# A change to a kernel

A Trainium2 kernel in raw Bass. Each change is traced through the code before it is run; then its result is given, and at the end why.

## The inputs

From the reference program:

~~~python
kernel_name = 'mk_flamingo_gated_d1_seqx_r8_5731e6'
~~~

The reference program's inputs, by name, type and shape:

~~~text
x: float32 [8, 256, 256]
ctx_2048: float32 [8, 64, 256]
itok_Sx4_0_63: int32 [256, 4]
g_xattn: float32 [1]
g_ffn: float32 [1]
L0_xattn_desc_router: float32 [64, 256]
L0_xattn_W_q: float32 [256, 256]
L0_xattn_b_q: float32 [256]
L0_ffn_gate_w: float32 [256, 8]
L0_ffn_gate_b: float32 [8]
L0_ffn_fc1_w: float32 [8, 256, 1024]
L0_ffn_fc1_b: float32 [8, 1024]
L0_ffn_fc2_w: float32 [8, 1024, 256]
L0_ffn_fc2_b: float32 [8, 256]
L0_ffn_alpha: float32 [8]
~~~

## The kernel

This version passes the check below. Parts that the changes do not touch are left out, as marked.

~~~python
from contextlib import ExitStack
import concourse.bass as bass
from concourse import mybir
ALU = mybir.AluOpType
ACT = mybir.ActivationFunctionType
AX = mybir.AxisListType
F32 = mybir.dt.float32
F16 = mybir.dt.float16
I32 = mybir.dt.int32
U32 = mybir.dt.uint32
P = 128
X_SCALE = 16.0
W_SCALE = 128.0
H_SCALE = 16.0
MASKED = -1.0e30
EPS = 1e-5
class Count:
    def __init__(self):
        self.n = 0
    def up(self, by=1):
        self.n += by
        return self.n
def flamingo_block(nc, x, ctx_sets, token_sets, g_xattn, g_ffn, desc, w_q, b_q, gate_w, gate_b,
                   fc1_w, fc1_b, fc2_w, fc2_b, alpha, out):
    B, S, D = x.shape
    NS = ctx_sets.shape[1]
    KSET = token_sets.shape[1]
    E, _, F = fc1_w.shape
    T = B * S
    NT = T // P
    GT = 4
    NG = NT // GT
    KC = D // P
    FC = F // P
    HALVES = S // P
    CAP = T + P
    TILES = (2 * T - E) // P + E
    SPARE = TILES - 2 * T // P
    W_COMB = D
    W_TOK = W_COMB + E
    ROW = W_TOK + 1
    NU = 2 * E
    NSTAGE = 4
    NX = 4
    UNROLL = 8
    LOOPS = (TILES - NX) // UNROLL
# ... lines 47 to 49 left out
    xsort = nc.dram_tensor("xsort", [E * CAP + SPARE * P, ROW], I32, kind="Internal").ap()
    with ExitStack() as stack:
        def sb(name, shape, dt=F32):
            return stack.enter_context(nc.sbuf_tensor(name, shape, dt))
        def sem(name):
            return stack.enter_context(nc.semaphore(name))
# ... lines 56 to 65 left out
        xn = sb("xn", [P, GT, D])
        xn1 = w2lo[:, E - 1].rearrange("p f d -> p (f d)").bitcast(F32).rearrange("p (t d) -> p t d", t=GT)
        xnT = sb("xnT", [P, 2, 2, KC, P])
        rows = sb("rows", [P, 2, GT, ROW], I32)
        early = rows[:, :, :, :].rearrange("p g t w -> p (g t w)").bitcast(F32)
        wq_sb = early[:, 0:2 * D].rearrange("p (c d) -> p c d", c=KC)
        bq_bc = early[:, 2 * D:3 * D].rearrange("p (c q) -> p c q", c=KC)
# ... lines 73 to 75 left out
        ctx_sb = ctx_buf[0:NS, :, :]
        descT = sb("descT", [P, KC, NS])
# ... lines 78 to 81 left out
        gcol = sb("gcol", [P, 2])
        tg = sb("tg", [P, 2])
        tg_gelu = sb("tg_gelu", [P, 2])
        gw_sb = sb("gw_sb", [P, KC, E])
        gb_bc = sb("gb_bc", [P, E])
        alpha_bc = sb("alpha_bc", [P, E])
        b2_sb = sb("b2_sb", [E, D])
        bias_cols = sb("bias_cols", [P, E * FC + KC])
        b1T = bias_cols[:, 0:E * FC].rearrange("p (e f) -> p e f", e=E)
        bq_col = bias_cols[:, E * FC:E * FC + KC]
        ident = sb("ident", [P, P])
        ident16 = sb("ident16", [P, P], F16)
        ones = sb("ones", [P, P])
        before = sb("before", [P, P])
# ... lines 96 to 104 left out
        rstd1 = sb("rstd1", [P, NT])
        shift1 = sb("shift1", [P, NT])
        mv2 = sb("mv2", [P, NT, 2])
        rstd2 = sb("rstd2", [P, NT])
        shift2 = sb("shift2", [P, NT])
# ... lines 110 to 149 left out
        te_i = sb("te_i", [1, TILES], I32)
# ... lines 151 to 163 left out
        bank = [stack.enter_context(nc.psum_tensor(f"bank{i}", [P, 512], F32)) for i in range(8)]
        x_in = [sem(f"x_in{g}") for g in range(NG)]
        small_in = sem("small_in")
        small2_in = sem("small2_in")
        ctx_in = sem("ctx_in")
        w_in = [sem(f"w_in{s}") for s in range(NSTAGE)]
        w_hi = sem("w_hi")
        w_lo = sem("w_lo")
# ... lines 172 to 175 left out
        gates_ready = sem("gates_ready")
        descT_ps = sem("descT_ps")
        descT_sb = sem("descT_sb")
        proj_ps = sem("proj_ps")
        proj_ready = sem("proj_ready")
        stats1 = sem("stats1")
        stats2 = sem("stats2")
        ln1 = sem("ln1")
        xn1_done = sem("xn1_done")
        tr1_ps = sem("tr1_ps")
# ... lines 186 to 196 left out
        xn2_done = sem("xn2_done")
        tr2_ps = sem("tr2_ps")
        hi_ready = sem("hi_ready")
        row_ready = sem("row_ready")
# ... lines 201 to 206 left out
        rank_read = sem("rank_read")
# ... lines 208 to 233 left out
        add_started = sem("add_started")
        added = sem("added")
        NSMALL, NSMALL2 = 5, 6
        def unit_parts(u):
            e = u // 2
            if u % 2 == 0:
                return w1hi[:, e].rearrange("p k f -> p (k f)"), w1lo[:, e].rearrange("p k f -> p (k f)")
            return w2hi[:, e].rearrange("p k f -> p (k f)"), w2lo[:, e].rearrange("p k f -> p (k f)")
        STEPS = NG + 3
        UNITS = [1, 2, 2, 2, 2, 2, 1]
        LATE = [2, 2, 0, 0]
        unit_at = [sum(UNITS[:s]) for s in range(STEPS + 1)]
        late_at = [unit_at[-1] + sum(LATE[:i]) for i in range(NX + 1)]
        assert late_at[-1] == NU and all(late_at[i] >= min(2 * (i + 1), NU) for i in range(NX))
# ... lines 248 to 258 left out
        def _(sp):
            def load_unit(u):
                e, s = u // 2, stage_of[u]
                if before_in[u] is not None:
                    sp.wait_ge(w_hi, before_in[u] + 1)
                    sp.wait_ge(w_lo, before_in[u] + 1)
                if u % 2 == 0:
                    src = fc1_w[e].rearrange("(k p) f -> p k f", p=P)
                    dst = stage_buf[s].rearrange("p (k f) -> p k f", k=KC)
                else:
                    src = fc2_w[e].rearrange("(k p) d -> p k d", p=P)
                    dst = stage_buf[s].rearrange("p (k d) -> p k d", k=FC)
                sp.dma_start(dst, src).then_inc(w_in[s], 16)
            for g in range(NG):
                sp.dma_start(xs[:, g * GT:(g + 1) * GT, :], xt[:, g * GT:(g + 1) * GT, :]).then_inc(x_in[g], 16)
            sp.wait_ge(small_in, 16 * NSMALL)
            sp.wait_ge(small2_in, 16 * NSMALL2)
            for u in range(NSTAGE):
                load_unit(u)
            sp.wait_ge(pool_const, 3)
            for k in range(SPARE):
                sp.dma_start(xsort[E * CAP + k * P:E * CAP + (k + 1) * P, :], pad_row[:, :]).then_inc(spare_out, 16)
            sp.dma_start(out[T:T + P, :], pad_row[:, 0:D].bitcast(F32)).then_inc(pad_out_init, 16)
            for u in range(NSTAGE, unit_at[-1]):
                load_unit(u)
            sp.wait_ge(pads_ready, 1)
            for e in range(E):
                at = sp.value_load(pad_at[0:1, e:e + 1], min_val=e * CAP, max_val=e * CAP + T)
                sp.dma_start(xsort[bass.ds(at, P), :], pad_row[:, :]).then_inc(pads_out, 16)
            def load_tile(i, s):
                row = sp.value_load(tr_i[0:1, bass.ds(i, 1)], min_val=0, max_val=E * CAP + (SPARE - 1) * P)
                sp.dma_start(xg[:, s, :], xsort[bass.ds(row, P), :]).then_inc(xg_in[s], 16)
            sp.wait_ge(table_ready, 1)
            for r in range(2):
                sp.wait_ge(scattered[r], 16 * 4 * GT)
            sp.wait_ge(spare_out, 16 * SPARE)
            sp.wait_ge(pads_out, 16 * E)
            for i in range(NX):
                load_tile(i, i)
            for u in range(unit_at[-1], NU):
                load_unit(u)
            with sp.Fori(1, TILES // NX) as m:
                for s in range(NX):
                    sp.wait_ge(cur_ready, m * NX + (s + 1 - NX))
                    load_tile(m * NX + s, s)
            for i in range(TILES // NX * NX, TILES):
                sp.wait_ge(cur_ready, i - NX + 1)
                load_tile(i, i % NX)
        @block.tensor
        def _(pe):
            pe.wait_ge(small_in, 16 * NSMALL)
            pe.wait_ge(pool_const, 1)
            for c in range(KC):
                mm = pe.transpose(bank[2][:, c * NS:(c + 1) * NS], desc_sb[:, c * P:(c + 1) * P], ident[0:NS, 0:NS])
            mm.then_inc(descT_ps, 1)
            nb = E * FC + KC
            pe.transpose(bank[4][:, 0:nb], bias_rows[:, :], ident[0:nb, 0:nb]).then_inc(b1T_ps, 1)
            pe.wait_ge(descT_sb, 1)
            for k in range(KC):
                for c in range(KC):
                    pe.matmul(bank[3][:, k * NS:(k + 1) * NS], wq_sb[:, c, k * P:(k + 1) * P], descT[:, c, :],
                              start=(c == 0), stop=(c == KC - 1))
            for c in range(KC):
                mm = pe.matmul(bank[3][:, 2 * NS:3 * NS], bq_bc[:, c, :], descT[:, c, :],
                               start=(c == 0), stop=(c == KC - 1))
            mm.then_inc(proj_ps, 1)
            def transposed_pairs(ln, g, rows_in, done_sem, ps_sem, rhs, n, put):
                base = pair_at[(ln, g)]
                def products(j):
                    pe.wait_ge(tr_pairs, base + j + 1)
                    for t in range(2):
                        q = 2 * j + t
                        for k in range(KC):
                            mm = pe.matmul(put[:, q * n:(q + 1) * n], xnT[:, (base + j) % 2, t, k, :], rhs[:, k, :],
                                           start=(k == 0), stop=(k == KC - 1))
                    mm.then_inc(pair_used, 1)
                for j in range(2):
                    pe.wait_ge(done_sem, g * GT + 2 * j + 2)
                    if base + j >= 2:
                        pe.wait_ge(tr_pairs, base + j - 1)
                    for t in range(2):
                        for k in range(KC):
                            mm = pe.transpose(bank[(base + j) % 2][:, (t * KC + k) * P:(t * KC + k + 1) * P],
                                              rows_in[:, 2 * j + t, k * P:(k + 1) * P], ident[:, :])
                    mm.then_inc(ps_sem, 1)
                products(0)
                products(1)
            def scores(g):
                if g == 0:
                    pe.wait_ge(proj_ready, 1)
                if g >= 2:
                    pe.wait_ge(scores_read, g - 1)
                transposed_pairs(1, g, xn1, xn1_done, tr1_ps, proj, NS, bank[2 + g % 2])
            def attention(g):
                pe.wait_ge(wset_ready, g + 1)
                if g == 0:
                    pe.wait_ge(b1T_sb, 1)
                if g >= 3:
                    pe.wait_ge(combT_sb, g - 2)
                for t in range(GT):
                    mm = pe.transpose(bank[4][0:NS, t * P:(t + 1) * P], wsum[:, t, :], ident[:, :])
                mm.then_inc(wT_ps, 1)
                pe.wait_ge(wT_sb, g + 1)
                if g == 0:
                    pe.wait_ge(ctx_in, 16)
                for j in range(2):
                    if g == 1:
                        pe.wait_ge(x1_ready, j + 1)
                    if g == 2:
                        pe.wait_ge(x1_ready, 2 + j + 1)
                    if g >= 3:
                        pe.wait_ge(init_ready, 2 * (g - 3) + j + 1)
                    for t in range(2):
                        q = 2 * j + t
                        mm = pe.matmul(bank[5 + j][:, t * D:(t + 1) * D], wT[:, q, :],
                                       ctx_sb[:, (g * GT + q) // HALVES, :], start=True, stop=True)
                    mm.then_inc(attn_ps, 1)
            def logits(g):
                if g >= 1:
                    pe.wait_ge(rank_read, g)
                if g == 0:
                    pe.wait_ge(small2_in, 16 * NSMALL2)
                transposed_pairs(2, g, xn, xn2_done, tr2_ps, gw_sb, E, bank[7])
            def ranks(g):
                pe.wait_ge(picks_ready, g + 1)
                if g == NG - 1:
                    pe.matmul(bank[7][:, GT * E:(GT + 1) * E], ones[:, :], earlier[:, NT, :],
                              start=True, stop=True).then_inc(count_ps, 1)
                tiles = slice(g * GT, (g + 1) * GT)
                pe.matmul(bank[7][:, 0:GT * E], before[:, :], picks[:, tiles, :].rearrange("p t e -> p (t e)"),
                          start=True, stop=False)
                pe.matmul(bank[7][:, 0:GT * E], ones[:, :], earlier[:, tiles, :].rearrange("p t e -> p (t e)"),
                          start=False, stop=True).then_inc(rank_ps, 1)
            def bias2(g):
                pe.wait_ge(comb_ready, g + 1)
                pe.wait_ge(wT_sb, min(g + 3, NG))
                for t in range(GT):
                    mm = pe.transpose(bank[4][0:E, t * P:(t + 1) * P], comb[:, g % 2, t, :], ident[:, :])
                mm.then_inc(combT_ps, 1)
                pe.wait_ge(combT_sb, g + 1)
                for j in range(2):
                    pe.wait_ge(x1_ready, 2 * min(g + 2, NG - 1) + j + 1)
                    if g + 2 >= NG:
                        pe.wait_ge(init_ready, 2 * (g - 1) + j + 1)
                    for t in range(2):
                        mm = pe.matmul(bank[5 + j][:, t * D:(t + 1) * D], combT[:, 2 * j + t, :], b2_sb[:, :],
                                       start=True, stop=True)
                    mm.then_inc(b2_ps, 1)
            scores(0)
            for s in range(STEPS):
                if 0 <= s - 1 < NG:
                    attention(s - 1)
                if 0 <= s - 2 < NG:
                    logits(s - 2)
                if s + 1 < NG:
                    scores(s + 1)
                if 0 <= s - 3 < NG:
                    bias2(s - 3)
                if 0 <= s - 2 < NG:
                    ranks(s - 2)
            def transpose_tile(i, s):
                pe.wait_ge(xg_in[s % NX], i // NX * 16 + 16 if isinstance(i, int) else (i - s % NX) * (16 // NX) + 16)
                if not (isinstance(i, int) and i < 2):
                    pe.wait_ge(xT_sb, i - 1)
                part = xg[:, s % NX, 0:D].bitcast(F16)
                tb = bank[6 + s % 2][:, 0:D].bitcast(F16)
                for q in range(2 * KC):
                    mm = pe.transpose(tb[:, q * P:(q + 1) * P], part[:, q * P:(q + 1) * P], ident16[:, :])
                mm.then_inc(xT_ps, 1)
            def fc1_operands(c, e):
                return [[w[:, bass.ds(e, 1), k, c * P:(c + 1) * P].rearrange("p a f -> p (a f)")
                         for w in (w1hi, w1lo)] for k in range(KC)]
            def fc2_operands(c, e):
                return [w[:, bass.ds(e, 1), c, :].rearrange("p a d -> p (a d)") for w in (w2hi, w2lo)]
# ... lines 433 to 446 left out
            def fc2(i, s, c, ws):
                yb = bank[4 + s % 2][:, 0:D]
                if c == 0 and not (isinstance(i, int) and i < 2):
                    pe.wait_ge(y_ready, i - 1)
                if c % (FC // 2) == 0:
                    pe.wait_ge(lo_done, i * 2 + (c // (FC // 2) + 1))
                hp = hhi[s % 2][:, c * P:(c + 1) * P]
                lp = hlo[s % 2][:, c * P:(c + 1) * P]
                for n, (h, w) in enumerate(((hp, ws[0]), (hp, ws[1]), (lp, ws[0]))):
                    mm = pe.matmul(yb, h, w, start=(c == 0 and n == 0), stop=(c == FC - 1 and n == 2))
                if c == FC - 1:
                    mm.then_inc(y_ps, 1)
            def expert_of(i):
                return pe.value_load(te_i[0:1, bass.ds(i, 1)], min_val=0, max_val=E - 1)
            def tile(i, s, e, e1, e2, nxt=True):
                for c in range(FC):
                    back, e_b, c_b = (2, e2, c + FC // 2) if c < FC // 2 else (1, e1, c - FC // 2)
                    w1 = fc1_operands(c, e) if e is not None else None
                    w2 = fc2_operands(c_b, e_b) if e_b is not None else None
                    if w1:
                        for k in range(KC):
                            for w in w1[k]:
                                pe.lower_ap(w, for_matmul_weights=True)
                    if w2:
                        for w in w2:
                            pe.lower_ap(w)
                    if w1:
                        fc1(i, s, c, w1)
                    if w2:
                        fc2(i - back, s + NX - back, c_b, w2)
                    if c == 2 and nxt:
                        transpose_tile(i + 1, s + 1)
            pe.wait_ge(table_ready, 1)
            pe.wait_ge(b2_ps, 2 * NG)
            pe.wait_ge(init_ready, 2 * NG)
            transpose_tile(0, 0)
            e2, e1 = None, None
            for i in range(NX):
                e = expert_of(i)
                pe.wait_ge(w_hi, min(2 * (i + 1), NU))
                pe.wait_ge(w_lo, min(2 * (i + 1), NU))
                tile(i, i, e, e1, e2)
                e2, e1 = e1, e
            pe.wait_ge(w_hi, NU)
            pe.wait_ge(w_lo, NU)
            with pe.Fori(0, LOOPS) as m:
                e2, e1 = expert_of(m * UNROLL + (NX - 2)), expert_of(m * UNROLL + (NX - 1))
                for s in range(UNROLL):
                    i = m * UNROLL + (NX + s)
                    e = expert_of(i)
                    tile(i, s % NX, e, e1, e2)
                    e2, e1 = e1, e
            tail = NX + LOOPS * UNROLL
            e2, e1 = expert_of(tail - 2), expert_of(tail - 1)
            for i in range(tail, TILES + 2):
                e = expert_of(i) if i < TILES else None
                tile(i, i % NX, e, e1, e2, nxt=(i < TILES - 1))
                e2, e1 = e1, e
        @block.scalar
        def _(act):
            for dst, src in (
# ... lines 508 to 511 left out
                (itok[:, :, :], token_sets.rearrange("(h p) k -> p h k", p=P)),
            ):
                act.dma_start(dst, src).then_inc(small_in, 16)
            for dst, src in (
                (gcol[:, 0:1], g_xattn.rearrange("(a b) -> a b", a=1).to_broadcast([P, 1])),
                (gcol[:, 1:2], g_ffn.rearrange("(a b) -> a b", a=1).to_broadcast([P, 1])),
                (gw_sb[:, :, :], gate_w.rearrange("(c p) e -> p c e", p=P)),
                (gb_bc[:, :], gate_b.rearrange("(a e) -> a e", a=1).to_broadcast([P, E])),
                (alpha_bc[:, :], alpha.rearrange("(a e) -> a e", a=1).to_broadcast([P, E])),
                (b2_sb[:, :], fc2_b[:, :]),
            ):
                act.dma_start(dst, src).then_inc(small2_in, 16)
            act.dma_start(ctx_sb[:, :, :], ctx_sets.rearrange("b n d -> n b d")).then_inc(ctx_in, 16)
            def normalise(ln, g, dst, rstd, shift, done_sem, ps_sem):
                for t in range(GT):
                    n = g * GT + t
                    act.activation(dst[:, t, :], xs[:, n, :], ACT.Identity, bias=shift[:, n:n + 1],
                                   scale=rstd[:, n:n + 1]).then_inc(done_sem, 1)
                for j in range(2):
                    u = pair_at[(ln, g)] + j
                    act.wait_ge(ps_sem, 2 * g + j + 1)
                    if u >= 2:
                        act.wait_ge(pair_used, u - 1)
                    act.activation(xnT[:, u % 2, :, :, :].rearrange("p t k q -> p (t k q)"), bank[u % 2][:, :],
                                   ACT.Copy).then_inc(tr_pairs, 1)
            def norm1(g):
                act.wait_ge(ln1, g + 1)
                if g >= 1:
                    act.wait_ge(tr1_ps, 2 * g)
                normalise(1, g, xn1, rstd1, shift1, xn1_done, tr1_ps)
            def norm2(g):
                act.wait_ge(ln2, g + 1)
                if g >= 1:
                    act.wait_ge(tr2_ps, 2 * g)
                    act.wait_ge(row_ready, g)
                normalise(2, g, xn, rstd2, shift2, xn2_done, tr2_ps)
            def rows_hi(g):
                act.wait_ge(xn2_done, (g + 1) * GT)
                if g >= 2:
                    act.wait_ge(scattered[g % 2], 16 * 2 * GT)
                act.activation(rows[:, g % 2, :, 0:P].bitcast(F16), xn[:, :, :], ACT.Copy).then_inc(hi_ready, 1)
            def weights_hi(u):
                act.wait_ge(w_in[stage_of[u]], 16 * nth_in[u])
                if u == NU - 4:
                    act.wait_ge(w_lo, u)
                act.activation(unit_parts(u)[0], stage_buf[stage_of[u]], ACT.Copy, scale=W_SCALE).then_inc(w_hi, 1)
            def store_rows(g):
                act.wait_ge(init_ready, 2 * (g + 1))
                act.dma_start(out_t[:, g * GT:(g + 1) * GT, :], xs[:, g * GT:(g + 1) * GT, :]).then_inc(out_init, 16)
            norm1(0)
            act.wait_ge(small2_in, 16 * NSMALL2)
            act.activation(tg[:, :], gcol[:, :], ACT.Tanh).then_inc(gates_ready, 1)
            for s in range(STEPS):
                if s < NG:
                    act.wait_ge(diff_ready, s + 1)
                    act.activation(ediff[:, s % 2, :], diff[:, s % 2, :], ACT.Exp).then_inc(exp_ready, 1)
                if 0 <= s - 1 < NG:
                    act.wait_ge(wT_ps, s)
                    act.activation(wT[:, :, :].rearrange("n t p -> n (t p)"), bank[4][0:NS, :], ACT.Copy).then_inc(wT_sb, 1)
                if 0 <= s - 2 < NG:
                    norm2(s - 2)
                if s + 1 < NG:
                    norm1(s + 1)
                if 0 <= s - 2 < NG:
                    rows_hi(s - 2)
                if 0 <= s - 3 < NG:
                    act.wait_ge(combT_ps, s - 2)
                    act.activation(combT[:, :, :].rearrange("e t p -> e (t p)"), bank[4][0:E, :], ACT.Copy).then_inc(combT_sb, 1)
                units = list(range(unit_at[s], unit_at[s + 1]))
                weights_hi(units[0])
                if 0 <= s - 2 < NG:
                    act.wait_ge(gdiff_ready, s - 1)
                    act.activation(gediff[:, s % 2, :], gdiff[:, s % 2, :], ACT.Exp).then_inc(gexp_ready, 1)
                for u in units[1:]:
                    weights_hi(u)
                if 0 <= s - 4 < NG:
                    store_rows(s - 4)
            store_rows(NG - 1)
            act.activation(tg_gelu[:, :], gcol[:, :], ACT.Gelu)
            def gelu(i, s, half):
                if half == 0:
                    act.wait_ge(b1_ready, i + 1)
                act.wait_ge(fc1_ps, i * 2 + (half + 1))
                if not (isinstance(i, int) and i < 2):
                    act.wait_ge(lo_done, i * 2 + (half - 3))
                for c in range(FC // 2):
                    f = half * (FC // 2) + c
                    op = act.activation(h32[s % 2][:, f * P:(f + 1) * P],
                                        bank[2 * (s % 2) + half][:, c * P:(c + 1) * P], ACT.Gelu,
                                        bias=b1cur[:, s % NX, f:f + 1], scale=1.0 / (X_SCALE * W_SCALE))
                op.then_inc(gelu_done, 1)
            def weigh(i, s):
                act.wait_ge(cur_ready, i + 1)
                act.wait_ge(y_ps, i + 1)
                if not (isinstance(i, int) and i < 2):
                    act.wait_ge(added, i * 16 - 16)
                act.activation(y_sb[:, s % 2, :], bank[4 + s % 2][:, 0:D], ACT.Copy,
                               scale=wcur[:, s % NX:s % NX + 1]).then_inc(y_ready, 1)
            act.wait_ge(out_init, 16 * NG)
            def tile(i, s, first=False):
                gelu(i, s, 0)
                if not first:
                    weigh(i - 2, s + NX - 2)
                gelu(i, s, 1)
# ... lines 616 to 627 left out
        def _(v):
            done = Count()
            def row_stats(g, tiles, mv, stats_done):
                for t in tiles:
                    v.bn_stats(stats[:, g * GT + t, :], xs[:, g * GT + t, :]).then_inc(vec_step, 1)
                v.wait_ge(vec_step, done.up(len(tiles)))
                for t in tiles:
                    v.bn_aggr(mv[:, g * GT + t, :], stats[:, g * GT + t, :]).then_inc(stats_done, 1)
            def norm1_stats(g):
                v.wait_ge(x_in[g], 16)
                row_stats(g, range(GT), mv1, stats1)
            v.memset(ones[:, :], 1.0).then_inc(vec_step, 1)
            v.memset(earlier[:, 0, :], 0.0)
            v.wait_ge(vec_step, done.up())
            norm1_stats(0)
            v.wait_ge(small_in, 16 * NSMALL)
            v.wait_ge(pool_const, 3)
            v.wait_ge(b1T_ps, 1)
            v.tensor_copy(bias_cols[:, :], bank[4][:, 0:E * FC + KC]).then_inc(b1T_sb, 1)
            v.wait_ge(b1T_sb, 1)
            for c in range(KC):
                v.tensor_scalar(bq_bc[:, c, :], ones[:, :], bq_col[:, c:c + 1], None, ALU.mult)
            v.wait_ge(descT_ps, 1)
            v.tensor_copy(descT[:, :, :].rearrange("p c n -> p (c n)"), bank[2][:, 0:KC * NS]).then_inc(descT_sb, 1)
            v.tensor_copy(itok_f[:, :, :], itok[:, :, :]).then_inc(vec_step, 1)
            v.tensor_copy(iota64[:, :], iota_i[:, :]).then_inc(vec_step, 1)
            v.tensor_copy(iota_t[:, :], iota_ti[:, :]).then_inc(vec_step, 1)
            v.tensor_copy(ident16[:, :], ident[:, :]).then_inc(vec_step, 1)
            v.wait_ge(vec_step, done.up(4))
            v.tensor_scalar(region[:, :], iota64[:, 0:E], float(CAP), None, ALU.mult).then_inc(vec_step, 1)
            for h in range(HALVES):
                v.tensor_scalar(maskbias[:, h, :], iota64[:, :], itok_f[:, h, 0:1], None, ALU.is_equal).then_inc(vec_step, 1)
            v.wait_ge(vec_step, done.up(3))
            for k in range(1, KSET):
# ... lines 662 to 664 left out
                v.wait_ge(vec_step, done.up(HALVES))
            v.tensor_scalar(maskbias[:, :, :], maskbias[:, :, :], -MASKED, MASKED, ALU.mult, ALU.add).then_inc(vec_step, 1)
            v.wait_ge(vec_step, done.up())
            v.wait_ge(proj_ps, 1)
            for h in range(HALVES):
                v.scalar_tensor_tensor(out=maskbias[:, h, :], in0=bank[3][:, 2 * NS:3 * NS], scalar=D ** -0.5,
                                       in1=maskbias[:, h, :], op0=ALU.mult, op1=ALU.add).then_inc(vec_step, 1)
            v.tensor_copy(proj[:, :, :].rearrange("p c n -> p (c n)"), bank[3][:, 0:KC * NS]).then_inc(proj_ready, 1)
            v.wait_ge(vec_step, done.up(HALVES))
# ... lines 674 to 688 left out
            def softmax_pair(e2, den_, pair, gate):
                v.tensor_scalar(den_[:, :], e2, 1.0, None, ALU.add).then_inc(vec_step, 1)
                v.wait_ge(vec_step, done.up())
                v.reciprocal(den_[:, :], den_[:, :]).then_inc(vec_step, 1)
                v.wait_ge(vec_step, done.up())
                v.tensor_scalar(pair[:, :, 0], den_[:, :], gate, None, ALU.mult).then_inc(vec_step, 1)
                v.wait_ge(vec_step, done.up())
                v.tensor_tensor(pair[:, :, 1], e2, pair[:, :, 0], ALU.mult).then_inc(vec_step, 1)
                v.wait_ge(vec_step, done.up())
# ... lines 698 to 714 left out
            def add_attention(g):
                for j in range(2):
                    v.wait_ge(attn_ps, 2 * g + j + 1)
                    pair = xs[:, g * GT + 2 * j:g * GT + 2 * j + 2, :].rearrange("p t d -> p (t d)")
                    v.tensor_tensor(pair, bank[5 + j][:, :], pair, ALU.add).then_inc(x1_ready, 1)
                    v.wait_ge(x1_ready, 2 * g + j + 1)
                    row_stats(g, range(2 * j, 2 * j + 2), mv2, stats2)
# ... lines 722 to 765 left out
            def slots(g):
# ... lines 767 to 770 left out
                for k in range(2):
                    v.tensor_tensor(oh_tmp[:, :, k, :], onehot[:, :, k, :], rank[:, :, :], ALU.mult).then_inc(vec_step, 1)
                v.wait_ge(vec_step, done.up(2))
                v.tensor_reduce(slot_f[:, :, :].rearrange("p t k -> p (t k)"),
# ... lines 775 to 782 left out
            def start_output(g):
                for j in range(2):
                    v.wait_ge(b2_ps, 2 * g + j + 1)
                    v.wait_ge(xn2_done, (g + 1) * GT)
                    pair = xs[:, g * GT + 2 * j:g * GT + 2 * j + 2, :].rearrange("p t d -> p (t d)")
                    v.tensor_tensor(pair, bank[5 + j][:, :], pair, ALU.add).then_inc(init_ready, 1)
            def weights_lo(u):
                v.wait_ge(w_hi, u + 1)
                hi, lo = unit_parts(u)
                v.scalar_tensor_tensor(out=lo, in0=stage_buf[stage_of[u]], scalar=W_SCALE, in1=hi,
                                       op0=ALU.mult, op1=ALU.subtract).then_inc(w_lo, 1)
            def table():
                v.wait_ge(count_ps, 1)
                v.tensor_copy(cnt[:, :], bank[7][:, GT * E:(GT + 1) * E]).then_inc(vec_step, 1)
                v.wait_ge(vec_step, done.up())
                v.tensor_tensor(pad_at[:, :], cnt[0:1, :], region[0:1, :], ALU.add).then_inc(pads_ready, 1)
                v.tensor_scalar(cnt_i[:, :], cnt[:, :], float(P - 1), None, ALU.add).then_inc(vec_step, 1)
                v.wait_ge(vec_step, done.up())
                v.tensor_single_scalar(tl_i[:, :], cnt_i[:, :], 7, op=ALU.logical_shift_right).then_inc(vec_step, 1)
                v.wait_ge(vec_step, done.up())
                v.tensor_scalar(tl[:, :], tl_i[:, :], 1.0, None, ALU.max).then_inc(vec_step, 1)
                v.wait_ge(vec_step, done.up())
                v.tensor_tensor_scan(ctl[:, :], ones[:, 0:E], tl[:, :], 0.0, ALU.mult, ALU.add).then_inc(vec_step, 1)
                v.wait_ge(vec_step, done.up())
                v.tensor_tensor(over[:, :, :], ctl[0:1, :].unsqueeze(1).to_broadcast([1, TILES, E]),
                                iota_t[:, :].unsqueeze(2).to_broadcast([1, TILES, E]), ALU.is_le).then_inc(vec_step, 1)
                v.wait_ge(vec_step, done.up())
                v.tensor_tensor(over2[:, :, :], over[:, :, :], tl[0:1, :].unsqueeze(1).to_broadcast([1, TILES, E]),
                                ALU.mult).then_inc(vec_step, 1)
                v.tensor_reduce(te_f[:, :], over[:, :, :], AX.X, ALU.add).then_inc(vec_step, 1)
                v.wait_ge(vec_step, done.up(2))
                v.tensor_reduce(tc_f[:, :], over2[:, :, :], AX.X, ALU.add).then_inc(vec_step, 1)
                v.tensor_scalar(te_i[:, :], te_f[:, :], float(E - 1), None, ALU.min).then_inc(vec_step, 1)
                v.wait_ge(vec_step, done.up(2))
                v.tensor_tensor(tc_f[:, :], iota_t[:, :], tc_f[:, :], ALU.subtract).then_inc(vec_step, 1)
                v.wait_ge(vec_step, done.up())
                v.tensor_scalar(tc_f[:, :], tc_f[:, :], float(P), None, ALU.mult).then_inc(vec_step, 1)
                v.wait_ge(vec_step, done.up())
                v.scalar_tensor_tensor(out=tr_i[:, :], in0=te_f[:, :], scalar=float(CAP), in1=tc_f[:, :],
                                       op0=ALU.mult, op1=ALU.add).then_inc(table_ready, 1)
# ... lines 823 to 845 left out
            def expert_of(i):
                return v.value_load(te_i[0:1, bass.ds(i, 1)], min_val=0, max_val=E - 1)
            def fetch(i, s, e):
                v.wait_ge(xT_ps, i + 1)
                if not (isinstance(i, int) and i < 2):
                    v.wait_ge(fc1_ps, i * 2 - 2)
                v.tensor_copy(xT[:, s % 2, :, :, :].rearrange("p a k q -> p (a k q)"),
                              bank[6 + s % 2][:, 0:D].bitcast(F16)).then_inc(xT_sb, 1)
                if not (isinstance(i, int) and i < NX):
                    v.wait_ge(gelu_done, i * 2 + (2 - 2 * NX))
                v.tensor_copy(b1cur[:, s % NX, :], b1T[:, bass.ds(e, 1), :].rearrange("p a f -> p (a f)")).then_inc(b1_ready, 1)
            def keep(i, s, e):
                if not (isinstance(i, int) and i < NX):
                    v.wait_ge(added, i * 16 + (16 - 16 * NX))
                v.tensor_copy(wcur[:, s % NX:s % NX + 1], xg[:, s % NX, bass.ds(e + W_COMB, 1)].bitcast(F32))
                v.tensor_copy(tokcur[:, s % NX:s % NX + 1], xg[:, s % NX, W_TOK:ROW].bitcast(U32)).then_inc(cur_ready, 1)
            def split(i, s, half):
                c = slice(half * (F // 2), (half + 1) * (F // 2))
                v.wait_ge(gelu_done, i * 2 + (half + 1))
                if not (isinstance(i, int) and i < 2):
                    v.wait_ge(y_ps, i - 1)
                v.tensor_scalar(hhi[s % 2][:, c], h32[s % 2][:, c], H_SCALE, None, ALU.mult).then_inc(hi_done, 1)
                v.wait_ge(hi_done, i * 2 + (half + 1))
                v.scalar_tensor_tensor(out=hlo[s % 2][:, c], in0=h32[s % 2][:, c], scalar=H_SCALE,
                                       in1=hhi[s % 2][:, c], op0=ALU.mult, op1=ALU.subtract).then_inc(lo_done, 1)
            def tile(i, s, e, e1, nxt=True, first=False):
                if nxt:
                    fetch(i + 1, s + 1, e)
                if not first:
                    keep(i - 1, s + NX - 1, e1)
                split(i, s, 0)
                split(i, s, 1)
# ... lines 878 to 896 left out
        def _(pool):
# ... lines 898 to 908 left out
            pool.iota(iota_i[:, :], pattern=[[1, NS]], base=0, channel_multiplier=0)
            pool.iota(iota_ti[:, :], pattern=[[1, TILES]], base=0, channel_multiplier=0).then_inc(pool_const, 1)
            pool.iota(pad_row[:, W_TOK:ROW], pattern=[[0, 1]], base=T, channel_multiplier=1).then_inc(pool_const, 1)
            def rstd_shift(mv, rstd, shift, g, scale, stats_done, ln_done):
                r = slice(g * GT, (g + 1) * GT)
                pool.wait_ge(stats_done, (g + 1) * GT)
                pool.tensor_scalar(rstd[:, r], mv[:, r, 1], EPS, scale ** -2, ALU.add, ALU.mult).then_inc(pool_step, 1)
                pool.tensor_scalar(shift[:, r], mv[:, r, 0], -1.0, None, ALU.mult).then_inc(pool_step, 1)
                pool.wait_ge(pool_step, step.up(2))
                pool.tensor_tensor(rstd[:, r], rstd[:, r], neg_half[:, :], ALU.pow).then_inc(pool_step, 1)
                pool.wait_ge(pool_step, step.up())
                pool.tensor_tensor(shift[:, r], shift[:, r], rstd[:, r], ALU.mult).then_inc(ln_done, 1)
            def rows_lo(g):
                if g >= 2:
                    pool.wait_ge(scattered[g % 2], 16 * 2 * GT)
                pool.wait_ge(hi_ready, g + 1)
                for t in range(GT):
                    pool.iota(rows[:, g % 2, t, W_TOK:ROW], pattern=[[0, 1]], base=(g * GT + t) * P,
                              channel_multiplier=1)
                pool.tensor_tensor(rows[:, g % 2, :, P:2 * P].bitcast(F16), xn[:, :, :],
                                   rows[:, g % 2, :, 0:P].bitcast(F16), ALU.subtract).then_inc(row_ready, 1)
            def scatter(g):
                pool.wait_ge(slots_ready, g + 1)
                pool.wait_ge(row_ready, g + 1)
                for t in range(GT):
                    for k in range(2):
                        pool.indirect_dma_start(
                            out=xsort[:, :], out_offset=bass.IndirectOffsetOnAxis(ap=slot_i[:, g, t, k:k + 1], axis=0),
                            in_=rows[:, g % 2, t, :], in_offset=None).then_inc(scattered[g % 2], 16)
            rstd_shift(mv1, rstd1, shift1, 0, 1.0, stats1, ln1)
            rstd_shift(mv1, rstd1, shift1, 1, 1.0, stats1, ln1)
# ... lines 940 to 947 left out
            def add_tile(i, s):
                pool.wait_ge(y_ready, i + 1)
                if not (isinstance(i, int) and i == 0):
                    pool.wait_ge(added, i * 16)
                pool.sem_inc(add_started, 1)
                pool.indirect_dma_start(
                    out=out[:, :], out_offset=bass.IndirectOffsetOnAxis(ap=tokcur[:, s:s + 1], axis=0),
                    in_=y_sb[:, s % 2, :], in_offset=None, compute_op=ALU.add).then_inc(added, 16)
# ... lines 956 to 965 left out
_INS = ['x', 'ctx_2048', 'itok_Sx4_0_63', 'g_xattn', 'g_ffn', 'L0_xattn_desc_router', 'L0_xattn_W_q',
        'L0_xattn_b_q', 'L0_ffn_gate_w', 'L0_ffn_gate_b', 'L0_ffn_fc1_w', 'L0_ffn_fc1_b', 'L0_ffn_fc2_w',
        'L0_ffn_fc2_b', 'L0_ffn_alpha']
def kernel(**inputs):
# ... lines 970 to 975 left out
    for name in _INS:
        a = _np.ascontiguousarray(inputs[name])
        arrays[f"in_{name}_dram"] = a
        args.append(nc.dram_tensor(f"in_{name}_dram", a.shape, _mybir.dt.from_np(a.dtype), kind="ExternalInput").ap())
    shape = inputs['x'].shape
    tokens = shape[0] * shape[1]
    out = nc.dram_tensor("out_dram", [tokens + 128, shape[2]], _mybir.dt.float32, kind="ExternalOutput").ap()
# ... lines 983 to 986 left out
~~~

## The check

Each version is built for the chip and then run in the instruction-level simulator with its race detector on. The run must end, and the outputs must be finite and agree with the reference within bounds. A version can fail by a data race, a semaphore race, a deadlock, NaN or inf, wrong values, a read of memory that it has not written, or a refusal by the build. The simulator fills memory that was never written with NaN and refuses most reads of bytes that still belong to an earlier tile. The race detector takes semaphore waits and drains, with what follows from them, as order. Queue order serves between TensorE's matmuls and transposes, except in the row-tile case below; on another engine it does not order a compute instruction's write after an earlier compute instruction's read, whatever the distance. It also counts as data races, when nothing orders them, two engines on one PSUM bank and 32-partition quadrant, reads included; two matmuls from different row tiles of one tiling mode into one bank and quadrant; and two Pool instructions in which different Q7 cores both read or both write the same 16 partitions, the cores being counted from each operand's start partition. A wait on an engine's compute instruction covers its earlier compute instructions. Most reads of SBUF or PSUM bytes last written under another tensor's name are refused, padding included.

## Change 1, to the kernel above

~~~diff
--- before.py
+++ after.py
@@ -176,6 +176,7 @@
         gates_ready = sem("gates_ready")
         descT_ps = sem("descT_ps")
         descT_sb = sem("descT_sb")
+        bq_ready = sem("bq_ready")
         proj_ps = sem("proj_ps")
         proj_ready = sem("proj_ready")
         stats1 = sem("stats1")
@@ -234,6 +235,7 @@
         add_started = sem("add_started")
         added = sem("added")
         NSMALL, NSMALL2 = 5, 6
+        xn2_of = [xn] * (NG - 1) + [xn1]
         def unit_parts(u):
             e = u // 2
             if u % 2 == 0:
@@ -241,7 +243,7 @@
             return w2hi[:, e].rearrange("p k f -> p (k f)"), w2lo[:, e].rearrange("p k f -> p (k f)")
         STEPS = NG + 3
         UNITS = [1, 2, 2, 2, 2, 2, 1]
-        LATE = [2, 2, 0, 0]
+        LATE = [0, 1, 1, 2]
         unit_at = [sum(UNITS[:s]) for s in range(STEPS + 1)]
         late_at = [unit_at[-1] + sum(LATE[:i]) for i in range(NX + 1)]
         assert late_at[-1] == NU and all(late_at[i] >= min(2 * (i + 1), NU) for i in range(NX))
@@ -269,8 +271,22 @@
                     src = fc2_w[e].rearrange("(k p) d -> p k d", p=P)
                     dst = stage_buf[s].rearrange("p (k d) -> p k d", k=FC)
                 sp.dma_start(dst, src).then_inc(w_in[s], 16)
-            for g in range(NG):
+            def load_tokens(g):
                 sp.dma_start(xs[:, g * GT:(g + 1) * GT, :], xt[:, g * GT:(g + 1) * GT, :]).then_inc(x_in[g], 16)
+            load_tokens(0)
+            for dst, src in (
+                (gcol[:, 0:1], g_xattn.rearrange("(a b) -> a b", a=1).to_broadcast([P, 1])),
+                (gcol[:, 1:2], g_ffn.rearrange("(a b) -> a b", a=1).to_broadcast([P, 1])),
+                (gw_sb[:, :, :], gate_w.rearrange("(c p) e -> p c e", p=P)),
+                (gb_bc[:, :], gate_b.rearrange("(a e) -> a e", a=1).to_broadcast([P, E])),
+                (alpha_bc[:, :], alpha.rearrange("(a e) -> a e", a=1).to_broadcast([P, E])),
+                (b2_sb[:, :], fc2_b[:, :]),
+            ):
+                sp.dma_start(dst, src).then_inc(small2_in, 16)
+            load_tokens(1)
+            sp.dma_start(ctx_sb[:, :, :], ctx_sets.rearrange("b n d -> n b d")).then_inc(ctx_in, 16)
+            load_tokens(2)
+            load_tokens(3)
             sp.wait_ge(small_in, 16 * NSMALL)
             sp.wait_ge(small2_in, 16 * NSMALL2)
             for u in range(NSTAGE):
@@ -318,6 +334,7 @@
                 for c in range(KC):
                     pe.matmul(bank[3][:, k * NS:(k + 1) * NS], wq_sb[:, c, k * P:(k + 1) * P], descT[:, c, :],
                               start=(c == 0), stop=(c == KC - 1))
+            pe.wait_ge(bq_ready, 1)
             for c in range(KC):
                 mm = pe.matmul(bank[3][:, 2 * NS:3 * NS], bq_bc[:, c, :], descT[:, c, :],
                                start=(c == 0), stop=(c == KC - 1))
@@ -341,11 +358,11 @@
                             mm = pe.transpose(bank[(base + j) % 2][:, (t * KC + k) * P:(t * KC + k + 1) * P],
                                               rows_in[:, 2 * j + t, k * P:(k + 1) * P], ident[:, :])
                     mm.then_inc(ps_sem, 1)
+                if ln == 1 and g == 0:
+                    pe.wait_ge(proj_ready, 1)
                 products(0)
                 products(1)
             def scores(g):
-                if g == 0:
-                    pe.wait_ge(proj_ready, 1)
                 if g >= 2:
                     pe.wait_ge(scores_read, g - 1)
                 transposed_pairs(1, g, xn1, xn1_done, tr1_ps, proj, NS, bank[2 + g % 2])
@@ -378,7 +395,7 @@
                     pe.wait_ge(rank_read, g)
                 if g == 0:
                     pe.wait_ge(small2_in, 16 * NSMALL2)
-                transposed_pairs(2, g, xn, xn2_done, tr2_ps, gw_sb, E, bank[7])
+                transposed_pairs(2, g, xn2_of[g], xn2_done, tr2_ps, gw_sb, E, bank[7])
             def ranks(g):
                 pe.wait_ge(picks_ready, g + 1)
                 if g == NG - 1:
@@ -408,14 +425,18 @@
             for s in range(STEPS):
                 if 0 <= s - 1 < NG:
                     attention(s - 1)
-                if 0 <= s - 2 < NG:
+                if 0 <= s - 2 < NG - 1:
                     logits(s - 2)
                 if s + 1 < NG:
                     scores(s + 1)
+                if s == NG + 1:
+                    ranks(NG - 1)
                 if 0 <= s - 3 < NG:
                     bias2(s - 3)
-                if 0 <= s - 2 < NG:
+                if 0 <= s - 2 < NG - 1:
                     ranks(s - 2)
+                if s == NG:
+                    logits(NG - 1)
             def transpose_tile(i, s):
                 pe.wait_ge(xg_in[s % NX], i // NX * 16 + 16 if isinstance(i, int) else (i - s % NX) * (16 // NX) + 16)
                 if not (isinstance(i, int) and i < 2):
@@ -456,8 +477,10 @@
                     mm = pe.matmul(yb, h, w, start=(c == 0 and n == 0), stop=(c == FC - 1 and n == 2))
                 if c == FC - 1:
                     mm.then_inc(y_ps, 1)
-            def expert_of(i):
-                return pe.value_load(te_i[0:1, bass.ds(i, 1)], min_val=0, max_val=E - 1)
+            def experts(i, n):
+                return nc.values_load_multi_w_load_instructions(
+                    te_i[0:1, bass.ds(i, n)], engines=[mybir.EngineType.PE], min_val=0, max_val=E - 1,
+                    skip_runtime_bounds_check_because="table() keeps the experts within 0 .. E - 1")[1]
             def tile(i, s, e, e1, e2, nxt=True):
                 for c in range(FC):
                     back, e_b, c_b = (2, e2, c + FC // 2) if c < FC // 2 else (1, e1, c - FC // 2)
@@ -480,28 +503,21 @@
             pe.wait_ge(b2_ps, 2 * NG)
             pe.wait_ge(init_ready, 2 * NG)
             transpose_tile(0, 0)
-            e2, e1 = None, None
+            es = [None, None, *experts(0, NX)]
             for i in range(NX):
-                e = expert_of(i)
-                pe.wait_ge(w_hi, min(2 * (i + 1), NU))
-                pe.wait_ge(w_lo, min(2 * (i + 1), NU))
-                tile(i, i, e, e1, e2)
-                e2, e1 = e1, e
+                pe.wait_ge(w_hi, 2 * (i + 1))
+                pe.wait_ge(w_lo, 2 * (i + 1))
+                tile(i, i, es[i + 2], es[i + 1], es[i])
             pe.wait_ge(w_hi, NU)
             pe.wait_ge(w_lo, NU)
             with pe.Fori(0, LOOPS) as m:
-                e2, e1 = expert_of(m * UNROLL + (NX - 2)), expert_of(m * UNROLL + (NX - 1))
+                es = experts(m * UNROLL + (NX - 2), UNROLL + 2)
                 for s in range(UNROLL):
-                    i = m * UNROLL + (NX + s)
-                    e = expert_of(i)
-                    tile(i, s % NX, e, e1, e2)
-                    e2, e1 = e1, e
+                    tile(m * UNROLL + (NX + s), s % NX, es[s + 2], es[s + 1], es[s])
             tail = NX + LOOPS * UNROLL
-            e2, e1 = expert_of(tail - 2), expert_of(tail - 1)
+            es = [*experts(tail - 2, TILES - tail + 2), None, None]
             for i in range(tail, TILES + 2):
-                e = expert_of(i) if i < TILES else None
-                tile(i, i % NX, e, e1, e2, nxt=(i < TILES - 1))
-                e2, e1 = e1, e
+                tile(i, i % NX, es[i - tail + 2], es[i - tail + 1], es[i - tail], nxt=(i < TILES - 1))
         @block.scalar
         def _(act):
             for dst, src in (
@@ -512,16 +528,6 @@
                 (itok[:, :, :], token_sets.rearrange("(h p) k -> p h k", p=P)),
             ):
                 act.dma_start(dst, src).then_inc(small_in, 16)
-            for dst, src in (
-                (gcol[:, 0:1], g_xattn.rearrange("(a b) -> a b", a=1).to_broadcast([P, 1])),
-                (gcol[:, 1:2], g_ffn.rearrange("(a b) -> a b", a=1).to_broadcast([P, 1])),
-                (gw_sb[:, :, :], gate_w.rearrange("(c p) e -> p c e", p=P)),
-                (gb_bc[:, :], gate_b.rearrange("(a e) -> a e", a=1).to_broadcast([P, E])),
-                (alpha_bc[:, :], alpha.rearrange("(a e) -> a e", a=1).to_broadcast([P, E])),
-                (b2_sb[:, :], fc2_b[:, :]),
-            ):
-                act.dma_start(dst, src).then_inc(small2_in, 16)
-            act.dma_start(ctx_sb[:, :, :], ctx_sets.rearrange("b n d -> n b d")).then_inc(ctx_in, 16)
             def normalise(ln, g, dst, rstd, shift, done_sem, ps_sem):
                 for t in range(GT):
                     n = g * GT + t
@@ -541,15 +547,17 @@
                 normalise(1, g, xn1, rstd1, shift1, xn1_done, tr1_ps)
             def norm2(g):
                 act.wait_ge(ln2, g + 1)
-                if g >= 1:
+                if g == NG - 1:
+                    act.wait_ge(tr1_ps, 2 * NG)
+                elif g >= 1:
                     act.wait_ge(tr2_ps, 2 * g)
                     act.wait_ge(row_ready, g)
-                normalise(2, g, xn, rstd2, shift2, xn2_done, tr2_ps)
+                normalise(2, g, xn2_of[g], rstd2, shift2, xn2_done, tr2_ps)
             def rows_hi(g):
                 act.wait_ge(xn2_done, (g + 1) * GT)
                 if g >= 2:
                     act.wait_ge(scattered[g % 2], 16 * 2 * GT)
-                act.activation(rows[:, g % 2, :, 0:P].bitcast(F16), xn[:, :, :], ACT.Copy).then_inc(hi_ready, 1)
+                act.activation(rows[:, g % 2, :, 0:P].bitcast(F16), xn2_of[g][:, :, :], ACT.Copy).then_inc(hi_ready, 1)
             def weights_hi(u):
                 act.wait_ge(w_in[stage_of[u]], 16 * nth_in[u])
                 if u == NU - 4:
@@ -568,7 +576,7 @@
                 if 0 <= s - 1 < NG:
                     act.wait_ge(wT_ps, s)
                     act.activation(wT[:, :, :].rearrange("n t p -> n (t p)"), bank[4][0:NS, :], ACT.Copy).then_inc(wT_sb, 1)
-                if 0 <= s - 2 < NG:
+                if 0 <= s - 2 < NG - 1:
                     norm2(s - 2)
                 if s + 1 < NG:
                     norm1(s + 1)
@@ -577,6 +585,8 @@
                 if 0 <= s - 3 < NG:
                     act.wait_ge(combT_ps, s - 2)
                     act.activation(combT[:, :, :].rearrange("e t p -> e (t p)"), bank[4][0:E, :], ACT.Copy).then_inc(combT_sb, 1)
+                if s == NG:
+                    norm2(NG - 1)
                 units = list(range(unit_at[s], unit_at[s + 1]))
                 weights_hi(units[0])
                 if 0 <= s - 2 < NG:
@@ -642,13 +652,14 @@
             norm1_stats(0)
             v.wait_ge(small_in, 16 * NSMALL)
             v.wait_ge(pool_const, 3)
+            v.wait_ge(descT_ps, 1)
+            v.tensor_copy(descT[:, :, :].rearrange("p c n -> p (c n)"), bank[2][:, 0:KC * NS]).then_inc(descT_sb, 1)
             v.wait_ge(b1T_ps, 1)
             v.tensor_copy(bias_cols[:, :], bank[4][:, 0:E * FC + KC]).then_inc(b1T_sb, 1)
             v.wait_ge(b1T_sb, 1)
             for c in range(KC):
-                v.tensor_scalar(bq_bc[:, c, :], ones[:, :], bq_col[:, c:c + 1], None, ALU.mult)
-            v.wait_ge(descT_ps, 1)
-            v.tensor_copy(descT[:, :, :].rearrange("p c n -> p (c n)"), bank[2][:, 0:KC * NS]).then_inc(descT_sb, 1)
+                op = v.tensor_scalar(bq_bc[:, c, :], ones[:, :], bq_col[:, c:c + 1], None, ALU.mult)
+            op.then_inc(bq_ready, 1)
             v.tensor_copy(itok_f[:, :, :], itok[:, :, :]).then_inc(vec_step, 1)
             v.tensor_copy(iota64[:, :], iota_i[:, :]).then_inc(vec_step, 1)
             v.tensor_copy(iota_t[:, :], iota_ti[:, :]).then_inc(vec_step, 1)
@@ -788,6 +799,8 @@
                     v.tensor_tensor(pair, bank[5 + j][:, :], pair, ALU.add).then_inc(init_ready, 1)
             def weights_lo(u):
                 v.wait_ge(w_hi, u + 1)
+                if u == NU - 1:
+                    v.wait_ge(row_ready, NG)
                 hi, lo = unit_parts(u)
                 v.scalar_tensor_tensor(out=lo, in0=stage_buf[stage_of[u]], scalar=W_SCALE, in1=hi,
                                        op0=ALU.mult, op1=ALU.subtract).then_inc(w_lo, 1)
@@ -925,7 +938,7 @@
                 for t in range(GT):
                     pool.iota(rows[:, g % 2, t, W_TOK:ROW], pattern=[[0, 1]], base=(g * GT + t) * P,
                               channel_multiplier=1)
-                pool.tensor_tensor(rows[:, g % 2, :, P:2 * P].bitcast(F16), xn[:, :, :],
+                pool.tensor_tensor(rows[:, g % 2, :, P:2 * P].bitcast(F16), xn2_of[g][:, :, :],
                                    rows[:, g % 2, :, 0:P].bitcast(F16), ALU.subtract).then_inc(row_ready, 1)
             def scatter(g):
                 pool.wait_ge(slots_ready, g + 1)
~~~

### Trace

**Step 1. Hunks in order.**
- New semaphore `bq_ready`.
- `xn2_of`: `xn` for groups 0..NG-2, `xn1` for the last.
- `LATE` goes from `[2,2,0,0]` to `[0,1,1,2]`.
- SP takes the six `small2_in` loads and the `ctx_in` load, between token loads.
- PE waits on `bq_ready` before the third bank 3 product.
- The `proj_ready` wait moves behind the first score transposes.
- `logits` reads `xn2_of[g]`. `logits(NG-1)` moves to the end of step NG, and `ranks(NG-1)` moves ahead of `bias2` in step NG+1.
- PE gets `experts(i, n)` and the `es` lists.
- Act drops the moved loads. `norm2(NG-1)` uses `xn1` and moves into step NG, after `combT`, before `weights_hi`. `rows_hi` uses `xn2_of`.
- Vector copies `descT` first and posts `bq_ready`. `weights_lo(NU-1)` waits on `row_ready` NG.
- Pool's `rows_lo` reads `xn2_of[g]`.

**Step 2. Numbers.** Bank 5+j holds two rows of D, so D = 256 and KC = 2. Seven UNITS give STEPS = 7 and NG = 4, so T = 2048 and NT = 16. The units sum to 12 and LATE to 4, so NU = 16 and E = 8. TILES = 31 + 8 = 39, LOOPS = 4, tail = 36. The xn1 view of `w2lo[:, E-1]` gives FC = 8.

**Step 3. LATE.** `late_at` is [12, 12, 13, 14, 16]. The assert needs 12≥2, 12≥4, 13≥6, 14≥8, and it holds. Tiles 0 to 3 use experts at most 0 to 3, hence units up to 8, which are done in the first twelve. Before its loop PE waits for 16. The callers of `late_at` are left out.

**Step 4. Moved loads.** Counts stay 6 × 16 on `small2_in` and 16 on `ctx_in`. Act still waits for 96 before `Tanh`, PE before `logits(0)`, and `ctx_in` before the attention products. SP's own wait follows its own issues, so it can be met.

**Step 5. bq and descT.** Could PE read `bq_bc` early? Vector posts `bq_ready` on the last `tensor_scalar`, and PE waits for it before `bq_bc[:, c, :]`. Vector reads bank 2 after `descT_ps` while PE may be writing bank 4 or bank 3, which are other banks. It reads bank 4 after `b1T_ps`. Closed.

**Step 6. proj_ready.** The transposes of `scores(0)` write banks 0 and 1 and need `xn1_done` and `ident`, the latter covered by `pool_const`. The products that write bank 2 and read `proj` still follow the wait, and `proj_ready` comes after the bank 2 copy on Vector. Nothing is exposed.

**Step 7. Experts.** The first list covers 0..3 behind two Nones, so tile 0 gets (es[2], None, None). In the loop at m = 3, `experts(26, 10)` reads 26..35, and tile 28+s takes es[s+2] = 28+s. The tail `experts(34, 5)` reads 34..38, and tiles 39 and 40 get None. All indices are inside 39, and `table_ready` is waited for first. Ten live values need more PE registers; the Trainium skill does not say how many there are.

**Step 8. xn1 as group 3's buffer.** Its last score readers end at `tr1_ps` 8, and act waits for `2 * NG` = 8. New readers are the PE transposes (`xn2_done`), act's `rows_hi` (`xn2_done` 16) and Pool's `rows_lo` (`hi_ready` 4). Unit 15 overwrites the bytes: `weights_lo(15)` waits for `row_ready` 4, which follows `hi_ready` 4. PE's reads precede `ranks(3)` and so `count_ps`, which `table()` waits for. The memory order holds if `table()` precedes the late units on Vector.

**Step 9. Pair order.** PE still runs scores 0, 1, 2, logits 0, scores 3, logits 1, 2, 3, and act matches. The bank alternation is unchanged.

**Step 10. Can step 4 finish?** Act at s = 4 runs wT(3), `norm2(2)`, `rows_hi(2)`, combT(1), then `norm2(3)`, then `weights_hi(units[0])`, then `gdiff_ready` 3 and the Exp that makes `gexp_ready` 3.

Inside `norm2(3)`, `normalise` waits for `tr2_ps` 2·3+0+1 = 7. That increment is from `logits(3)`, whose first line is `pe.wait_ge(rank_read, g)` with g = 3. So act stands before Exp(2) until Vector has read the ranks of group 2.

PE reaches that wait after attention(3), `logits(2)`, `bias2(1)` and `ranks(2)`. combT(1) sits ahead of `norm2(3)` on act, so `bias2(1)` is served.

**Step 11. Does Vector read group 2's ranks without Exp(2)?** `slots(2)` uses `rank`, and `rank_read` belongs to that read; its line is left out, as is Vector's step loop. The printed code narrows the order. `scatter(g)` waits only for `slots_ready` and `row_ready`, then sends a whole row, including the E words at `W_COMB`.

Neither `rows_hi` (columns 0:P) nor `rows_lo` (P:2P and W_TOK) writes those words, so Vector does, and they need the softmax of `gediff`. For the passing scatter to be ordered, Vector must write them before it posts `slots_ready`. That puts `combine_weights(2)`, which needs `gexp_ready` 3, before the end of `slots(2)`. The definitions stand in the order `combine_weights`, `slots`.

If the calls follow it, the cycle closes: act waits for `tr2_ps` 7, PE for `rank_read` 3, Vector for `gexp_ready` 3, and act posts that only after `norm2(3)`. A `weights_lo` call for act's `units[0]` of that step before `slots(2)` would close the same cycle through `w_hi`.

In the version before, `norm2(3)` came in step 5, after Exp(2), so either Vector order ran. An escape needs the rank read placed ahead of `combine_weights` with `slots_ready` behind it.

**Step 12. Step 5.** PE runs `ranks(3)` (`picks_ready` 4), then `bias2(2)`. Act's combT(2) waits for the latter. This is live if Vector calls `route(3)` before `start_output(2)`; that call order is left out.

**Step 13. Weighing.** The buffer swap, the loads, `bq_ready` and the expert lists are guarded by printed waits. The ring in steps 10 and 11 is the weak place: its act and PE sides are printed, and the Vector side is inferred from what `scatter` must rely on. If the ring holds, it stops every schedule. The forecast is a deadlock in step 4 of the pipeline, with uncertainty from the unseen Vector loop.

Verdict before the run: it deadlocks (chance of passing: 37 in 100).

### Result

The version deadlocked.

~~~text
DeadlockException: Deadlock detected!
simulate(): machine quiescent with 10 timeline(s) still parked — deadlock:
  Core 0: ACT waits for PE, PE waits for DVE, DVE waits for ACT.
  The program has branches, so an instruction said to be still to come may never run.
  Core 0: ACT is stuck at I-4824 (EventSemaphore, just before kernel.py:541): tr2_ps (Sem140) is 6 and must be >= 7. PE I-693 (Matmult, kernel.py:358) would add 1, but comes 4 instructions after I-689, where PE is stuck; 1 more instruction would add to it.
  Core 0: PE is stuck at I-689 (EventSemaphore, just before kernel.py:358): rank_read (Sem149) is 2 and must be >= 3. DVE I-5721 (TensorTensor, kernel.py:779) would add 1, but comes 8 instructions after I-5706, where DVE is stuck; 1 more instruction would add to it.
  Core 0: DVE is stuck at I-5706 (TensorScalarPtr, kernel.py:701): gexp_ready (Sem145) is 2 and must be >= 3. ACT I-4832 (Activation, kernel.py:594) would add 1, but comes 5 instructions after I-4824, where ACT is stuck; 1 more instruction would add to it.
  Core 0: SP is stuck at I-98 (DMACopy, kernel.py:273): w_lo (Sem112) is 6 and must be >= 7. DVE I-5733 (TensorScalarPtr, kernel.py:805) would add 1, but comes 15 instructi
~~~

## Trying a fix

Steps 10 and 11 found it: ACT's tr2_ps 6 of 7, PE's rank_read 2 of 3 and DVE's gexp_ready 2 of 3 are that ring. `norm2(NG - 1)` must follow Exp(2); SP's w_lo 6 of 7, on the cut line, merely trails.

~~~diff
--- before.py
+++ after.py
@@ -586,6 +586,4 @@
                     act.wait_ge(combT_ps, s - 2)
                     act.activation(combT[:, :, :].rearrange("e t p -> e (t p)"), bank[4][0:E, :], ACT.Copy).then_inc(combT_sb, 1)
-                if s == NG:
-                    norm2(NG - 1)
                 units = list(range(unit_at[s], unit_at[s + 1]))
                 weights_hi(units[0])
@@ -593,4 +591,6 @@
                     act.wait_ge(gdiff_ready, s - 1)
                     act.activation(gediff[:, s % 2, :], gdiff[:, s % 2, :], ACT.Exp).then_inc(gexp_ready, 1)
+                if s == NG:
+                    norm2(NG - 1)
                 for u in units[1:]:
                     weights_hi(u)
~~~

Act now posts gexp_ready 3 before `normalise` waits for tr2_ps 7, so Vector can reach rank_read 3, which the message places before its next w_lo. `norm2(3)` stays in step NG, in `xn1`, and the pair order is unchanged. The remaining risk is step 12: if Vector runs `start_output(2)` before the picks of group 3, `ranks(3)` ahead of `bias2(2)` deadlocks. A race hidden so far is less likely. Chance of passing: 77 in 100.

The patched version passed the check.

The pass confirms that, with `norm2(NG - 1)` behind Exp(2), the ring is gone and step 12's order completes; the patched version was not run on a chip. It cures the fault. It gives up group 3's normalising ahead of `weights_hi(7)` and Exp(2), but keeps it in step NG and in `xn1`. The try's "must follow Exp(2)" is too strict: by the printed waits, `rank_read` could instead be waited for behind the transposes, since within `logits` only the products write bank 7, and `norm2(NG - 1)` does not wait for group 3's products. That is untested.

## Why change 1 failed

The deciding rule is in the code and the message: each queue stops at an unmet wait, and the increments behind that wait stay unposted, so waits that form a ring never end. Before the change, ACT's program order kept each group's Exp ahead of the next group's `norm2`, with its pair copies.

A chip would hang too: the Trainium skill's page on debugging hangs names unsatisfiable semaphore waits as a cause.

The trace in hindsight. Steps 10 and 11 decided it, and both hold. On recount, one detail of step 5 is false: PE cannot be writing bank 3 during Vector's bank 2 copy, because it first waits for `descT_sb`, which that copy posts; the step's conclusion stands.

Step 11 had to infer DVE's order, since `combine_weights`, the part of `slots` that reads the ranks and the step loop are left out. The message confirms that the `gexp_ready` wait precedes the rank read; the alternative through `weights_lo(units[0])` was not what stopped DVE. Step 7's doubt about PE registers is settled for the build, because a program ran. Step 12's doubt was not reached in the failing run; the patched version keeps `ranks(NG - 1)` before `bias2(2)` and passed, so that order completes in the simulator. The same pass covers step 8's condition on `table()`.

To carry over. When a stage is moved earlier on one in-order queue, list every wait inside its helpers and follow each producer through the other queues, checking whether any needs an instruction the move has now placed behind that wait.
